# A change to a kernel

A Trainium2 kernel in Tile for eight cores. Each change is traced through the code before it is run; then its result is given, and at the end why.

## The inputs

From the reference program:

~~~python
kernel_name = 'mk_audio_tower_d1_tok_audfeat512_r4_ec619f'
~~~

The reference program's inputs, by name, type and shape, before any split over the cores:

~~~text
x: bfloat16 [32, 125, 64]
L0_tok_kernel: bfloat16 [9, 64, 128]
L0_tok_bias: bfloat16 [128]
L0_attn_Wk: bfloat16 [128, 128]
L0_attn_bk: bfloat16 [128]
L0_attn_Wv: bfloat16 [128, 128]
L0_attn_bv: bfloat16 [128]
L0_attn_Wq: bfloat16 [128, 128]
L0_attn_bq: bfloat16 [128]
L0_attn_Wo: bfloat16 [128, 128]
L0_attn_bo: bfloat16 [128]
L0_ffn_gate_w: bfloat16 [8, 128]
L0_ffn_base_w1: bfloat16 [8, 256, 128]
L0_ffn_spline_w1: bfloat16 [8, 256, 128, 8]
L0_ffn_scaler_w1: bfloat16 [8, 256, 128]
L0_ffn_base_w2: bfloat16 [8, 256, 128]
L0_ffn_spline_w2: bfloat16 [8, 256, 128, 8]
L0_ffn_scaler_w2: bfloat16 [8, 256, 128]
L0_ffn_base_w3: bfloat16 [8, 128, 256]
L0_ffn_spline_w3: bfloat16 [8, 128, 256, 8]
L0_ffn_scaler_w3: bfloat16 [8, 128, 256]
~~~

## The kernel

This version passes the check below.

~~~python
import contextlib
import numpy as np
import concourse.bass as bass
import concourse.tile as tile
from concourse import mybir
from concourse.kernels.custom_comms.mesh import tile_mesh_allgather_device
AF = mybir.ActivationFunctionType
OP = mybir.AluOpType
BF = mybir.dt.bfloat16
FH = mybir.dt.float16
F32 = mybir.dt.float32
I32 = mybir.dt.int32
U32 = mybir.dt.uint32
SH = ("core_a", "core_b", "hbm")
ALL = [list(range(8))]
T = 117
NB = 4
NT = T * NB
E = 8
P = 128
GR = ((0, 64), (64, 96), (96, 112), (112, 120), (120, 128))
def input_shard_spec():
    spec = {"x": (SH, None, None)}
    for w in ("1", "2", "3"):
        spec["L0_ffn_base_w" + w] = (SH, None, None)
        spec["L0_ffn_scaler_w" + w] = (SH, None, None)
        spec["L0_ffn_spline_w" + w] = (SH, None, None, None)
    return spec
def kernel(tc, ins, outs):
    nc = tc.nc
    out = outs[0]
    ctx = contextlib.ExitStack()
    with ctx:
        cst = ctx.enter_context(tc.sbuf_pool(name="cst", bufs=1))
        mw = ctx.enter_context(tc.sbuf_pool(name="mw", bufs=1))
        wstk = contextlib.ExitStack()
        ctx_c = contextlib.ExitStack()
        raw = wstk.enter_context(tc.sbuf_pool(name="raw", bufs=1))
        dp = ctx.enter_context(tc.tile_pool(name="dp", bufs=1, space=bass.MemoryType.DRAM))
        ps = ctx.enter_context(tc.psum_pool(name="ps", bufs=6))
        V = nc.vector
        A = nc.scalar
        G = nc.gpsimd
        PE = nc.tensor
        def psum(shape, dt=F32):
            return ps.tile(shape, dt, tag="ps", name="ps")
        ii = np.arange(T)
        dd = ii[None, :] - ii[:, None]
        mask_np = np.where(dd > 0, 0.1 * np.power(0.9, np.maximum(dd - 1, 0)), 0.0).astype(np.float32)
        cen_np = np.arange(10) - 4.5
        cols = [
            np.eye(P),
            np.pad(mask_np, ((0, P - T), (0, 0))),
            np.tile(np.arange(8)[None, :], (P, 1)),
            np.tile(cen_np[None, :], (P, 1)),
            np.tile(-cen_np[None, :], (P, 1)),
            np.zeros((P, 0)),
            np.zeros((P, 0)),
            np.tile(((7 - np.arange(8)) / 16.0)[None, :], (P, 1)),
            np.tile(np.repeat([lo + 1 for lo, _ in GR], E)[None, :], (P, 1)),
            np.tile(np.repeat([hi - lo for lo, hi in GR], E)[None, :], (P, 1)),
            np.tile(np.array([1e9, 1e9] + [hi - lo + 0.5 for lo, hi in GR] + [0.5])[None, :], (P, 1)),
        ]
        offs = np.cumsum([0] + [c.shape[1] for c in cols])
        ctab = nc.inline_tensor(np.ascontiguousarray(np.concatenate(cols, axis=1).astype(np.float32)))
        cp = cst.tile([P, int(offs[-1])], F32, name="cp")
        itab = nc.inline_tensor(np.concatenate([np.eye(P), np.tile(np.arange(1, 129)[None, :], (P, 1)),
                                                np.pad((dd > 0).astype(np.float32), ((0, P - T), (0, 0)))], axis=1).astype(mybir.dt.np(BF)))
        cb = cst.tile([P, 2 * P + T], BF, name="cb")
        A.dma_start(cb[:], itab[:, :])
        ident = cb[:, 0:P]
        iota1 = cb[:, P:2 * P]
        tri = cb[:T, 2 * P:]
        dw = np.arange(125)[:, None] - np.arange(T)[None, :]
        btab = nc.inline_tensor(((dw >= 0) & (dw < 9)).astype(np.float32))
        band = raw.tile([125, T], F32, name="band")
        def cc(i, p=P):
            return cp[:p, int(offs[i]):int(offs[i + 1])]
        identf = cc(0)
        dmask = cc(1, T)
        iota8 = cc(2)
        cen = cc(3)
        ncen = cc(4)
        ones = cst.tile([P, P], BF, name="ones")
        V.memset(ones[:], 1.0)
        warm = cst.tile([1, 1], F32, name="warm")
        A.activation(warm[:], ones[0:1, 0:1], AF.Silu)
        xd = [raw.tile([125, 2, 128], BF, name="xd%d" % i) for i in range(2)]
        for i in range(2):
            V.memset(xd[i][96:125, :, 64:128], 0.0)
            nc.sync.dma_start(xd[i][:, :, 0:64], ins["x"][2 * i:2 * i + 2].rearrange("b t c -> t b c"))
            A.dma_start(xd[i][0:124, :, 64:128], ins["x"][2 * i:2 * i + 2, 1:125, :].rearrange("b t c -> t b c"))
        kern = raw.tile([P, 4, 128], BF, name="kern")
        kern8 = raw.tile([64, 128], BF, name="kern8")
        kr = ins["L0_tok_kernel"]
        raw1 = raw.tile([P, 2, P, 8], BF, name="raw1")
        raw2 = raw.tile([P, 2, P, 8], BF, name="raw2")
        raw3 = raw.tile([P, 2, P, 8], BF, name="raw3")
        bs = [raw.tile([P, 2, P], BF, name="bs%d" % i) for i in range(3)]
        sc = [raw.tile([P, 2, P], BF, name="sc%d" % i) for i in range(3)]
        def small_w(eng, dst, nm, w, hf):
            src = ins["L0_ffn_%s_w%d" % (nm, w)][0]
            if w < 3:
                eng.dma_start(dst[:, hf], src[P * hf:P * hf + P])
            else:
                eng.dma_start(dst[:], src.rearrange("o (fh i) -> o fh i", i=P))
        S = nc.sync
        A.dma_start(kern8[:], kr[8])
        A.dma_start(band[:], btab[:, :])
        S.dma_start(kern[:], kr[0:8].rearrange("(j two) c f -> (two c) j f", two=2))
        for hf in range(2):
            sl = slice(P * hf, P * hf + P)
            small_w(S, sc[0], "scaler", 1, hf)
            S.dma_start(raw1[:, hf], ins["L0_ffn_spline_w1"][0, sl])
            small_w(S, sc[1], "scaler", 2, hf)
            S.dma_start(raw2[:, hf], ins["L0_ffn_spline_w2"][0, sl])
            small_w(S, bs[0], "base", 1, hf)
            small_w(S, bs[1], "base", 2, hf)
        S.dma_start(cp[:], ctab[:, :])
        small_w(S, sc[2], "scaler", 3, 0)
        small_w(S, bs[2], "base", 3, 0)
        S.dma_start(raw3[:], ins["L0_ffn_spline_w3"][0].rearrange("o (fh i) c -> o fh i c", i=P))
        tokb = raw.tile([T, 128], BF, name="tokb")
        bob = raw.tile([T, 128], BF, name="bob")
        wq_ = raw.tile([P, P], BF, name="wq_")
        wk_ = raw.tile([P, P], BF, name="wk_")
        wv_ = raw.tile([P, P], BF, name="wv_")
        wo_ = raw.tile([P, P], BF, name="wo_")
        bcol = raw.tile([P, 3], BF, name="bcol")
        gw = raw.tile([E, P], BF, name="gw")
        G.dma_start(tokb[:], ins["L0_tok_bias"][:].partition_broadcast(T))
        G.dma_start(bob[:], ins["L0_attn_bo"][:].partition_broadcast(T))
        G.dma_start(wk_[:], ins["L0_attn_Wk"][:, :])
        G.dma_start(wq_[:], ins["L0_attn_Wq"][:, :])
        G.dma_start(wv_[:], ins["L0_attn_Wv"][:, :])
        G.dma_start(wo_[:], ins["L0_attn_Wo"][:, :])
        for j, n in enumerate(("bk", "bq", "bv")):
            G.dma_start(bcol[:, j:j + 1], ins["L0_attn_" + n][:].unsqueeze(1))
        G.dma_start(gw[:], ins["L0_ffn_gate_w"][:, :])
        def small(n, shape, dt=F32):
            return cst.tile(shape, dt, name=n)
        HB = range(2)
        xT, pcs = [], []
        xsq = raw.tile([125, NB, 64], F32, name="xsq")
        xss = small("xss", [125, NB])
        for i in HB:
            sl = slice(2 * i, 2 * i + 2)
            V.tensor_tensor(xsq[:, sl], xd[i][:, :, 0:64], xd[i][:, :, 0:64], op=OP.mult)
            V.tensor_reduce(xss[:, sl], xsq[:, sl], axis=mybir.AxisListType.X, op=OP.add)
        for i in HB:
            pt = psum([P, 2, P], BF)
            for b in range(2):
                PE.transpose(pt[:, b, 0:125], xd[i][:, b], ident[:125, :125])
            xt_ = raw.tile([P, 2, 125], BF, name="xT%d" % i)
            V.tensor_copy(xt_[:], pt[:, :, 0:125])
            xT.append(xt_)
        wE = [cst.tile([P, E, 2, 9, P], BF, name="wE%d" % i) for i in range(2)]
        w3E = [cst.tile([P, E, 9, P], BF, name="w3E%d" % i) for i in range(2)]
        mW = [mw.tile([P, 2, 9, P], BF, name="mW%d" % i, tag="m%d" % i) for i in range(2)]
        mW3 = [mw.tile([P, 9, P], BF, name="mW3%d" % i, tag="n%d" % i) for i in range(2)]
        scT = [raw.tile([P, 2, P], BF, name="scT%d" % i) for i in range(3)]
        def prep_sc(w, js):
            n = len(js)
            pt = psum([P, 2, P], BF)
            for k, j in enumerate(js):
                PE.transpose(pt[:, k], sc[w][:, j], ident[:])
            A.copy(scT[w][:, js[0]:js[0] + n], pt[:, 0:n])
        def prep_bs(w, js):
            pt = psum([P, 2, P], BF)
            for k, j in enumerate(js):
                PE.transpose(pt[:, k], bs[w][:, j], ident[:])
            for k, j in enumerate(js):
                dst = mW[j][:, w, 8] if w < 2 else mW3[j][:, 8]
                A.copy(dst, pt[:, k])
        def prep_spline(w, j):
            src = (raw1, raw2, raw3)[w]
            pt = psum([P, 8, P], BF)
            for c in range(8):
                PE.transpose(pt[:, c], src[:, j, :, c], ident[:])
            dst = mW[j][:, w, 0:8] if w < 2 else mW3[j][:, 0:8]
            V.tensor_tensor(dst, pt[:], scT[w][:, j:j + 1].broadcast_to([P, 8, P]), op=OP.mult)
        cx = ctx_c.enter_context(tc.collective(replica_groups=ALL, shared_outs=[wE[0][:], wE[1][:], w3E[0][:], w3E[1][:]], sems=4))
        PAT = "R p w s o -> S p R w s o"
        pw = psum([T, NB])
        PE.matmul(pw[:], band[:], xss[:], start=True, stop=True)
        prep_sc(0, (0,))
        prep_spline(0, 0)
        prep_sc(1, (0,))
        prep_spline(1, 0)
        prep_bs(0, (0,))
        prep_bs(1, (0,))
        cx.remote_dma_broadcast_einops(wE[0][:], mW[0][:], remote_sem=cx.sems[0], repeat=PAT)
        for i in HB:
            pc = psum([T, 2, P])
            for b in range(2):
                for j in range(4):
                    PE.matmul(pc[:, b], xT[i][:, b, 2 * j:2 * j + T], kern[:, j], start=(j == 0), stop=False)
                PE.matmul(pc[:, b], xT[i][0:64, b, 8:8 + T], kern8[:], start=False, stop=True)
            pcs.append(pc)
        def rsqrt(y, x, tmp):
            V.tensor_scalar(y.bitcast(I32), x.bitcast(I32), -0.5, float(0x5f3759df), op0=OP.mult, op1=OP.add)
            for _ in range(2):
                V.tensor_tensor(tmp, y, y, op=OP.mult)
                V.scalar_tensor_tensor(tmp, tmp, -0.5, x, op0=OP.mult, op1=OP.mult)
                V.scalar_tensor_tensor(y, tmp, 1.5, y, op0=OP.add, op1=OP.mult)
        wr = small("wr", [T, NB])
        wsq = small("wsq", [T, NB])
        wt = small("wt", [T, NB])
        V.tensor_scalar(wsq[:], pw[:], 1e-30, None, op0=OP.max)
        rsqrt(wr[:], wsq[:], wt[:])
        V.scalar_tensor_tensor(wt[:], wr[:], -1e-7, wr[:], op0=OP.mult, op1=OP.mult)
        V.tensor_tensor(wr[:], wr[:], wt[:], op=OP.add)
        V.tensor_scalar(wr[:], wr[:], 1.0, 1.0 / (1.0 + 1e-7), op0=OP.min, op1=OP.mult)
        h, hbo, th1 = [], [], []
        for i in HB:
            t_ = raw.tile([T, 2, P], F32, name="th1_%d" % i)
            for b in range(2):
                A.activation(t_[:, b], pcs[i][:, b], AF.Tanh, scale=wr[:, 2 * i + b:2 * i + b + 1])
            th1.append(t_)
        for i in HB:
            h_ = raw.tile([T, 2, P], F32, name="h%d" % i)
            V.tensor_tensor(h_[:], th1[i][:], tokb[:].unsqueeze(1).broadcast_to([T, 2, P]), op=OP.add)
            V.tensor_scalar(h_[:], h_[:], 0.0, None, op0=OP.max)
            h.append(h_)
        def layernorm(dsts, srcs, n):
            mvs, rss = [], []
            for i in HB:
                st = small("st%s%d" % (n, i), [T, 2, 6])
                mv = small("mv%s%d" % (n, i), [T, 2, 2])
                rs = small("rs%s%d" % (n, i), [T, 2])
                for b in range(2):
                    V.bn_stats(st[:, b], srcs[i][:, b])
                for b in range(2):
                    V.bn_aggr(mv[:, b], st[:, b])
                ve = small("ve%s%d" % (n, i), [T, 2])
                tm = small("tm%s%d" % (n, i), [T, 2])
                V.tensor_scalar(ve[:], mv[:, :, 1], 1e-5, None, op0=OP.add)
                rsqrt(rs[:], ve[:], tm[:])
                mvs.append(mv)
                rss.append(rs)
            for i in HB:
                for b in range(2):
                    V.tensor_scalar(dsts[i][:, b], srcs[i][:, b], mvs[i][:, b, 0:1], rss[i][:, b:b + 1],
                                    op0=OP.subtract, op1=OP.mult)
        xn = [raw.tile([T, 2, P], BF, name="xn%d" % i) for i in HB]
        layernorm(xn, h, "1")
        for i in HB:
            hb_ = raw.tile([T, 2, P], F32, name="hbo%d" % i)
            G.tensor_tensor(hb_[:], h[i][:], bob[:].unsqueeze(1).broadcast_to([T, 2, P]), op=OP.add)
            hbo.append(hb_)
        prep_sc(0, (1,))
        prep_spline(0, 1)
        prep_sc(1, (1,))
        prep_spline(1, 1)
        prep_bs(0, (1,))
        prep_bs(1, (1,))
        cx.remote_dma_broadcast_einops(wE[1][:], mW[1][:], remote_sem=cx.sems[1], repeat=PAT)
        prep_sc(2, (0, 1))
        prep_bs(2, (0, 1))
        for j in range(2):
            prep_spline(2, j)
            cx.remote_dma_broadcast_einops(w3E[j][:], mW3[j][:], remote_sem=cx.sems[2 + j], repeat="R p s o -> S p R s o")
        for i, dst in enumerate((wE[0], wE[1], w3E[0], w3E[1])):
            cx.wait_inc(cx.sems[i], 16, acquire=[dst[:]])
        ctx_c.close()
        wvT = raw.tile([P, P], BF, name="wvT")
        wvo = raw.tile([P, P], BF, name="wvo")
        bvo = raw.tile([1, P], BF, name="bvo")
        gwT = raw.tile([P, E], F32, name="gwT")
        pt = psum([P, P], BF)
        PE.transpose(pt[:], wv_[:], ident[:])
        A.copy(wvT[:], pt[:])
        pt = psum([P, P])
        PE.matmul(pt[:], wvT[:], wo_[:], start=True, stop=True)
        A.copy(wvo[:], pt[:])
        pt = psum([1, P])
        PE.matmul(pt[:], bcol[:, 2:3], wo_[:], start=True, stop=True)
        A.copy(bvo[:], pt[:])
        pt = psum([P, E], BF)
        PE.transpose(pt[:], gw[:], ident[:E, :E])
        V.tensor_copy(gwT[:], pt[:])
        xnT, kT, qT, vo, sT = [], [], [], [], []
        for i in HB:
            pt = psum([P, 2, P], BF)
            for b in range(2):
                PE.transpose(pt[:, b, 0:T], xn[i][:, b], ident[:T, :T])
            t_ = raw.tile([P, 2, T], BF, name="xnT%d" % i)
            A.copy(t_[:], pt[:, :, 0:T])
            xnT.append(t_)
        for i in HB:
            pk = psum([P, 2, T])
            PE.matmul(pk[:], wk_[:], xnT[i][:], start=True, stop=True)
            pq = psum([P, 2, T])
            PE.matmul(pq[:], wq_[:], xnT[i][:], start=True, stop=True)
            k_ = raw.tile([P, 2, T], BF, name="kT%d" % i)
            q_ = raw.tile([P, 2, T], BF, name="qT%d" % i)
            A.activation(k_[:], pk[:], AF.Identity, bias=bcol[:, 0:1])
            V.tensor_scalar(q_[:], pq[:], bcol[:, 1:2], None, op0=OP.add)
            kT.append(k_)
            qT.append(q_)
        for i in HB:
            pS = psum([T, 2, T])
            for b in range(2):
                PE.matmul(pS[:, b], kT[i][:, b], qT[i][:, b], start=True, stop=True)
            s_ = raw.tile([T, 2, T], BF, name="sT%d" % i)
            V.tensor_tensor(s_[:], pS[:], dmask.unsqueeze(1).broadcast_to([T, 2, T]), op=OP.mult)
            sT.append(s_)
            pv = psum([T, 2, P])
            for b in range(2):
                PE.matmul(pv[:, b], xnT[i][:, b], wvo[:], start=True, stop=False)
                PE.matmul(pv[:, b], ones[0:1, 0:T], bvo[:], start=False, stop=True)
            v_ = raw.tile([T, 2, P], BF, name="vo%d" % i)
            A.copy(v_[:], pv[:])
            vo.append(v_)
        acc = raw.tile([T, NB, P], F32, name="acc")
        h2 = [acc[:, 2 * i:2 * i + 2] for i in HB]
        for i in HB:
            pa = psum([T, 2, P])
            for b in range(2):
                PE.matmul(pa[:, b], sT[i][:, b], vo[i][:, b], start=True, stop=True)
            V.tensor_tensor(h2[i], pa[:], hbo[i][:], op=OP.add)
        hd = dp.tile([NT, P], F32, name="hd")
        ghd = dp.tile([NT, 2], F32, name="ghd")
        nc.sync.dma_start(hd[:].rearrange("(b t) f -> t b f", b=NB), acc[:])
        acc2 = cst.tile([T, NB, P], F32, name="acc2")
        nc.sync.dma_start(acc2[:], hd[:].rearrange("(p j) f -> p j f", j=NB))
        ghp = cst.tile([T, NB, 2], F32, name="ghp")
        xt = [raw.tile([T, 2, P], F32, name="xt%d" % i) for i in HB]
        layernorm(xt, h2, "2")
        xtT = raw.tile([P, NB, T], F32, name="xtT")
        xv16 = cst.tile([P, NB, T], FH, name="xv16")
        xb = cst.tile([P, NB, T], BF, name="xb")
        lg = small("lg", [T, NB, E])
        for i in HB:
            sl = slice(2 * i, 2 * i + 2)
            pt = psum([P, 2, T])
            for b in range(2):
                PE.transpose(pt[:, b], xt[i][:, b], identf[:T, :T])
            A.activation(xv16[:, sl], pt[:], AF.Copy, scale=2.5)
            V.tensor_copy(xtT[:, sl], pt[:])
            A.activation(xb[:, sl], pt[:], AF.Silu)
        pg = psum([T, NB, E])
        for b in range(NB):
            PE.matmul(pg[:, b], xtT[:, b], gwT[:], start=True, stop=True)
        xtb = cst.tile([T, NB, P], BF, name="xtb")
        for i in HB:
            G.tensor_copy(xtb[:, 2 * i:2 * i + 2], xt[i][:])
        wstk.close()
        wk = ctx.enter_context(tc.sbuf_pool(name="wk", bufs=2, reuse_waits="tile"))
        xs = wk.tile([P, 8, NT], FH, name="xs", bufs=1)
        gfm = wk.tile([P, 5, 8, 2, 64], FH, name="gfm", bufs=1)
        gbm = wk.tile([P, 5, 2, 64], BF, name="gbm", bufs=1)
        lstk = contextlib.ExitStack()
        wl = lstk.enter_context(tc.sbuf_pool(name="wl", bufs=4, reuse_waits="tile"))
        ys = [ps.tile([T, NB, P], F32, tag="y%d" % k, name="y%d" % k, bufs=1) for k in range(2)]
        SQ6 = float(6.0 ** -0.5)
        SQ46 = float((4.0 / 6.0) ** 0.5)
        U16 = mybir.dt.uint16
        EPE = mybir.EngineType.PE
        EDV = mybir.EngineType.DVE
        RS = OP.subtract
        class Basis:
            def __init__(self, pool, v16, c0, nci, nact, n):
                self.v16, self.c0, self.nci, self.nact = v16, c0, nci, nact
                self.t, self.a, self.a2, self.s2 = [pool.tile([P, nci, n], FH, name=tg) for tg in ("bt", "ba", "ba2", "bs2")]
            def abs(self):
                absact(self.t, self.v16, self.c0, self.nact)
            def pre(self):
                absdve(self.t, self.v16, self.c0, self.nact, self.nci)
                V.tensor_scalar(self.a[:], self.t[:], 2.0, 2.0, op0=OP.min, op1=RS)
                V.tensor_scalar(self.t[:], self.t[:], 1.0, 1.0, op0=OP.min, op1=RS)
            def sq(self):
                A.activation(self.a2[:], self.a[:], AF.Square, scale=SQ6)
                A.activation(self.s2[:], self.t[:], AF.Square, scale=SQ46)
            def out(self, eng, dst):
                eng.tensor_tensor(dst, self.s2[:], self.a2[:], op=RS)
            def cube(self):
                V.tensor_tensor(self.a2[:], self.a2[:], self.a[:], op=OP.mult)
                V.tensor_tensor(self.s2[:], self.s2[:], self.t[:], op=OP.mult)
        def absact(t, v16, c0, nact):
            for c in range(nact):
                A.activation(t[:, c], v16, AF.Abs, bias=ncen[:, c0 + c:c0 + c + 1])
        def absdve(t, v16, c0, nact, nci):
            for c in range(nact, nci):
                V.tensor_scalar(t[:, c], v16, cen[:, c0 + c:c0 + c + 1], None, op0=RS)
            if nact < nci:
                ti = t[:, nact:].bitcast(U16)
                V.tensor_scalar(ti, ti, 0x7fff, None, op0=OP.bitwise_and)
        cnt = small("cnt", [P, E])
        c8 = small("c8", [P, E])
        ci8 = small("ci8", [P, E], U32)
        top = small("top", [T, NB, E])
        tix = small("tix", [T, NB, E], U32)
        sel = small("sel", [T, NB, E], BF)
        idx = small("idx", [T, NB, 2])
        hif = small("hif", [P, E])
        gd = small("gd", [T, NB, 1])
        nn = small("nn", [T, NB, 2])
        oh = small("oh", [T, NB, 2, E])
        ohs = small("ohs", [T, NB, E], BF)
        csp = small("csp", [T, NB, E], BF)
        eq5 = small("eq5", [P, 5, E])
        tb5 = small("tb5", [P, 5, E])
        base_e = small("base_e", [P, E])
        size_e = small("size_e", [P, E])
        posw = small("posw", [T, NB, E])
        val = small("val", [T, NB, E])
        poh = small("poh", [T, NB, 2, E])
        slot = small("slot", [T, NB, 2])
        ovf = small("ovf", [1, E], I32)
        ovn = small("ovn", [1, 1], I32)
        gh = small("gh", [T, NB, 2])
        gu = small("gu", [T, NB, 2])
        hreg = []
        prp = []
        i8b = cc(2, T).unsqueeze(1).broadcast_to([T, NB, E])
        def bE(x):
            return x[:T].unsqueeze(1).broadcast_to([T, NB, E])
        def gate_top():
            V.tensor_copy(lg[:], pg[:])
            for b in range(NB):
                V.max(top[:, b], lg[:, b])
            V.tensor_tensor(sel[:], lg[:], top[:, :, 1:2].broadcast_to([T, NB, E]), op=OP.is_ge)
        def gate_count():
            pcn = psum([P, E])
            for b in range(NB):
                PE.matmul(pcn[:], ones[:T, :], sel[:, b], start=(b == 0), stop=(b == NB - 1))
            return pcn
        def gate_rank(pcn):
            V.tensor_tensor(cnt[:], pcn[:], cc(7), op=OP.add)
            V.max(c8[:], cnt[:])
            V.max_index(ci8[:], c8[:], cnt[:])
            for k in range(2):
                hreg.append(nc.values_load(ci8[0:1, k:k + 1], engines=[EPE, EDV], min_val=0, max_val=7))
        def fillers():
            for b in range(NB):
                yield V.max_index(tix[:, b], top[:, b], lg[:, b])
            V.tensor_tensor(gd[:], top[:, :, 1:2], top[:, :, 0:1], op=RS)
            A.activation(gd[:], gd[:], AF.Tanh, scale=0.5)
            yield V.tensor_copy(idx[:], tix[:, :, 0:2])
            yield V.tensor_copy(hif[:], ci8[:])
            yield V.tensor_tensor(oh[:], cc(2, T).unsqueeze(1).unsqueeze(1).broadcast_to([T, NB, 2, E]),
                                  idx[:].unsqueeze(3).broadcast_to([T, NB, 2, E]), op=OP.is_equal)
            yield V.tensor_scalar(nn[:, :, 0:1], gd[:], -0.5, 0.5, op0=OP.mult, op1=OP.add)
            yield V.tensor_scalar(nn[:, :, 1:2], gd[:], 0.5, 0.5, op0=OP.mult, op1=OP.add)
            yield V.tensor_tensor(ohs[:], oh[:, :, 0], oh[:, :, 1], op=OP.add)
            yield V.tensor_tensor(eq5[:], hif[:, 2:7].unsqueeze(2).broadcast_to([P, 5, E]),
                                  iota8.unsqueeze(1).broadcast_to([P, 5, E]), op=OP.is_equal)
            for b in range(1, NB):
                yield V.tensor_tensor(csp[:, b], csp[:, b - 1], ohs[:, b - 1], op=OP.add)
            pr = psum([T, NB, E])
            PE.matmul(pr[:], tri[:], ohs[:], start=True, stop=False)
            PE.matmul(pr[:], ones[:T, :T], csp[:], start=False, stop=True)
            yield V.tensor_tensor(tb5[:], eq5[:], cc(8).rearrange("p (r e) -> p r e", e=E), op=OP.mult)
            yield V.tensor_reduce(base_e[:], tb5[:].rearrange("p r e -> p e r"), axis=mybir.AxisListType.X, op=OP.add)
            yield V.tensor_tensor(tb5[:], eq5[:], cc(9).rearrange("p (r e) -> p r e", e=E), op=OP.mult)
            yield V.tensor_reduce(size_e[:], tb5[:].rearrange("p r e -> p e r"), axis=mybir.AxisListType.X, op=OP.add)
            yield V.tensor_copy(posw[:], pr[:])
            for k in range(2):
                yield V.scalar_tensor_tensor(gu[:, :, k], idx[:, :, 0], hif[:T, k:k + 1], nn[:, :, 0], op0=OP.is_equal, op1=OP.mult)
                yield V.scalar_tensor_tensor(gh[:, :, k], idx[:, :, 1], hif[:T, k:k + 1], nn[:, :, 1], op0=OP.is_equal, op1=OP.mult)
            yield V.tensor_tensor(val[:], posw[:], bE(base_e), op=OP.add)
            yield V.tensor_tensor(posw[:], posw[:], bE(size_e), op=OP.is_lt)
            yield V.scalar_tensor_tensor(gh[:], gh[:], -1.0, gu[:], op0=OP.mult, op1=RS)
            yield V.tensor_tensor(val[:], val[:], posw[:], op=OP.mult)
            yield V.tensor_tensor(ovf[:], c8[0:1], cc(10, 1), op=OP.is_gt)
            yield V.tensor_tensor(poh[:], oh[:], val[:].unsqueeze(2).broadcast_to([T, NB, 2, E]), op=OP.mult)
            yield V.tensor_reduce(ovn[:], ovf[:], axis=mybir.AxisListType.X, op=OP.max)
            yield V.tensor_reduce(slot[:], poh[:], axis=mybir.AxisListType.X, op=OP.add)
        fl = fillers()
        def fill(n):
            for _ in range(n):
                next(fl, None)
        xbf = xb[:].rearrange("p b t -> p (b t)")
        xvf = xv16[:].rearrange("p b t -> p (b t)")
        def l1mm(pps, tasks, s, first, last):
            for ti, (reg, ob) in enumerate(tasks):
                for w in range(2):
                    PE.matmul(pps[ti][w][:], wE[ob][:, bass.ds(reg, 1), w, s, :].rearrange("p a o -> p (a o)"),
                              xs[:, s] if s < 8 else xbf, start=first, stop=last)
        def l1ev(pp, ob, i):
            hv = mw.tile([P, NT], F32, name="hv", tag="n%d" % i)
            hv16 = wk.tile([P, NT], FH, name="hv16")
            t1 = wk.tile([P, NT], F32, name="t1", bufs=1)
            A.activation(t1[:], pp[0][:], AF.Copy, scale=2.5)
            V.tensor_tensor(hv[:], t1[:], pp[1][:], op=OP.mult)
            V.tensor_scalar(hv16[:], hv[:], -6.0, 6.0, op0=OP.max, op1=OP.min)
            return hv, hv16
        def w3prep(reg, fh, par):
            wp = mw.tile([P, 13, P], BF, name="wp", tag="m%d" % par)
            wt = wt_pool.tile([P, 10, P], FH, name="wt", bufs=1)
            wq = wt_pool.tile([P, 10, P], BF, name="wq", bufs=2)
            V.memset(wp[:, 0:2], 0.0)
            V.memset(wp[:, 10:12], 0.0)
            V.tensor_copy(wp[:, 2:10].unsqueeze(1), w3E[fh][:, bass.ds(reg, 1), 0:8])
            V.tensor_scalar(wp[:, 12:13], w3E[fh][:, bass.ds(reg, 1), 8], -1.0, None, op0=OP.mult)
            G.tensor_tensor(wt[:], wp[:, 0:10], wp[:, 2:12], op=OP.add)
            G.tensor_tensor(wt[:], wt[:], wp[:, 1:11], op=RS)
            G.tensor_tensor(wq[:], wt[:], wp[:, 1:11], op=RS)
            return wp, wq
        def every4(f, j):
            return f.rearrange("p (t j) -> p j t", j=NB)[:, j]
        class L3:
            def __init__(self, y, hvs, ws, nacts, first, last):
                self.y, self.hvs, self.first, self.last = y, hvs, first, last
                self.wp, self.wq = ws
                self.s, self.q = [None, None], [None, None]
                self.nacts = nacts
            def silu(self):
                self.hb = wk.tile([P, NT], BF, name="hb")
                A.activation(self.hb[:], self.hvs[0][:], AF.Silu, scale=0.4)
            def abs(self, g):
                self.s[g] = wt_pool.tile([P, 5, NT], FH, name="ts", bufs=3)
                self.q[g] = wt_pool.tile([P, 5, NT], FH, name="tq", bufs=3)
                absact(self.s[g], self.hvs[1][:], 5 * g, self.nacts[g])
            def pre(self, g):
                s_ = self.s[g]
                absdve(s_, self.hvs[1][:], 5 * g, self.nacts[g], 5)
                V.tensor_scalar(s_[:], s_[:], 1.0, 1.0, op0=OP.min, op1=RS)
            def sq(self, g):
                A.activation(self.q[g][:], self.s[g][:], AF.Square, scale=SQ6)
            def cube(self, g):
                V.tensor_tensor(self.q[g][:], self.q[g][:], self.s[g][:], op=OP.mult)
            def mm(self, lhs, w, first, fin):
                for b in range(NB):
                    PE.matmul(self.y[:, b], every4(lhs, b), w, start=(first and b == 0), stop=(fin and b == NB - 1))
            def mm0(self):
                self.mm(self.hb[:], self.wp[:, 12], self.first, False)
            def tents(self, g):
                for c in range(5):
                    ci = 5 * g + c
                    if 1 <= ci <= 8:
                        self.mm(self.s[g][:, c], self.wp[:, 1 + ci], False, False)
            def cubes(self, g):
                fin = self.last and g == 1
                for b in range(NB):
                    for c in range(5):
                        PE.matmul(self.y[:, b], every4(self.q[g][:, c], b), self.wq[:, 5 * g + c], start=False,
                                  stop=(fin and b == NB - 1 and c == 4))
        def addy(y, g, dst=None):
            for b in range(NB):
                V.scalar_tensor_tensor((dst or acc2)[:, b], y[:, b], g(b), acc2[:, b], op0=OP.mult, op1=OP.add)
        SETS = [0, 1, 1, 1, 1]
        def cold_zero():
            G.memset(gbm[:, 1:].rearrange("p g h w -> p (g h w)").bitcast(F32), 0.0)
            for gi in range(1, 5):
                G.memset(gfm[:, gi].rearrange("p s h w -> p (s h w)").bitcast(F32), 0.0)
        def cold_gates():
            for k, g_ in enumerate((Gs, Gb)):
                for b in range(NB):
                    V.tensor_scalar(g_[:, b], iota1[:T], slot[:, b, k:k + 1], nn[:, b, k:k + 1], op0=OP.is_equal, op1=OP.mult)
            V.tensor_tensor(Gs[:], Gs[:], Gb[:], op=OP.add)
            V.tensor_scalar(Gb[:], Gs[:], 0.0, None, op0=OP.is_gt)
        def cold_gather():
            px = psum([P, P])
            for b in range(NB):
                PE.matmul(px[:], xtb[:, b], Gb[:, b], start=(b == 0), stop=(b == NB - 1))
            A.activation(gx16[:], px[:], AF.Copy, scale=2.5)
            for gi, (lo, hi) in enumerate(GR):
                o = 64 * SETS[gi]
                A.activation(gbm[:, gi, 0, lo - o:hi - o], px[:, lo:hi], AF.Silu)
            ppt = psum([64, 2, NB, P], BF)
            for st_ in range(2):
                for b in range(NB):
                    PE.transpose(ppt[:, st_, b, 0:T], Gs[:, b, 64 * st_:64 * st_ + 64], ident[:T, :T])
            A.copy(PT[:], ppt[:, :, :, 0:T])
        def cold_write(f, half):
            for gi, (lo, hi) in enumerate(GR):
                o = 64 * SETS[gi]
                V.tensor_tensor(gfm[:, gi, :, half, lo - o:hi - o], f.s2[:, :, lo:hi], f.a2[:, :, lo:hi], op=RS)
        def cold_l1(ob):
            p1 = psum([64, 2, 2, P])
            for gi in range(5):
                for s in (8, 0, 1, 2, 3, 4, 5, 6, 7):
                    PE.matmul(p1[:, SETS[gi]], gfm[:, gi, s, 0, :] if s < 8 else gbm[:, gi, 0, :],
                              wE[ob][:, bass.ds(cregs[gi], 1), :, s, :].rearrange("p a w o -> p (a w) o"),
                              start=(gi == 0 and s == 8), stop=(gi == 4 and s == 7))
            return p1
        def cold_ev(p1, ob):
            t1 = wk.tile([64, 2, P], F32, name="ct1", tag="t1", bufs=1)
            A.activation(t1[:], p1[:, :, 0], AF.Copy, scale=2.5)
            V.tensor_tensor(hg[:, :, ob], t1[:], p1[:, :, 1], op=OP.mult)
        def cold_mid():
            pT = psum([P, 2, 2, 64])
            for ob in range(2):
                for st_ in range(2):
                    PE.transpose(pT[:, ob, st_], hg[:, st_, ob], identf[:64, :64])
            V.tensor_scalar(chv16[:].rearrange("p a (s w) -> p a s w", s=2), pT[:], -6.0, 6.0, op0=OP.max, op1=OP.min)
            for gi, (lo, hi) in enumerate(GR):
                o = 64 * SETS[gi]
                A.activation(gbm[:, gi, :, lo - o:hi - o], pT[:, :, SETS[gi], lo - o:hi - o], AF.Silu, scale=0.4)
        def cold_l3():
            p3 = psum([64, 2, P])
            for gi in range(5):
                for fh in range(2):
                    for s in (8, 0, 1, 2, 3, 4, 5, 6, 7):
                        PE.matmul(p3[:, SETS[gi]], gfm[:, gi, s, fh, :] if s < 8 else gbm[:, gi, fh, :],
                                  w3E[fh][:, bass.ds(cregs[gi], 1), s, :].rearrange("p a o -> p (a o)"),
                                  start=(gi == 0 and fh == 0 and s == 8), stop=(gi == 4 and fh == 1 and s == 7))
            yc = wk.tile([64, 2, P], BF, name="yc", bufs=1)
            A.copy(yc[:], p3[:])
            p5 = psum([T, NB, P])
            for b in range(NB):
                for st_ in range(2):
                    PE.matmul(p5[:, b], every4(PT[:, st_].rearrange("s b t -> s (b t)"), b), yc[:, st_], start=(st_ == 0), stop=(st_ == 1))
            return p5
        def basis(g):
            return Basis(wl, xvf, 1 + 2 * g, 2, (2, 1, 1, 1)[g], NT)
        def bout(f, g, eng):
            f.out(eng, xs[:, 2 * g:2 * g + 2])
        V.memset(csp[:, 0], 0.0)
        f0, f1 = basis(0), basis(1)
        f0.abs()
        f1.abs()
        gate_top()
        pcn = gate_count()
        f0.pre()
        f0.sq()
        gate_rank(pcn)
        T01 = [(hreg[0], 0), (hreg[1], 0)]
        pps = [[psum([P, NT]) for _ in range(2)] for _ in range(2)]
        l1mm(pps, T01, 8, True, False)
        f2 = basis(2)
        f2.abs()
        f1.pre()
        f1.sq()
        f0.cube()
        bout(f0, 0, G)
        f3 = basis(3)
        f3.abs()
        fill(4)
        f2.pre()
        f2.sq()
        f1.cube()
        bout(f1, 1, G)
        l1mm(pps, T01, 0, False, False)
        l1mm(pps, T01, 1, False, False)
        f3.pre()
        f3.sq()
        f2.cube()
        bout(f2, 2, V)
        l1mm(pps, T01, 2, False, False)
        l1mm(pps, T01, 3, False, False)
        f3.cube()
        bout(f3, 3, V)
        l1mm(pps, T01, 4, False, False)
        l1mm(pps, T01, 5, False, False)
        l1mm(pps, T01, 6, False, False)
        l1mm(pps, T01, 7, False, True)
        lstk.close()
        wt_pool = ctx.enter_context(tc.sbuf_pool(name="wt", bufs=1, reuse_waits="tile"))
        Gs = wt_pool.tile([T, NB, P], BF, name="Gs")
        Gb = wt_pool.tile([T, NB, P], BF, name="Gb")
        PT = wt_pool.tile([64, 2, NB, T], BF, name="PT")
        gx16 = wt_pool.tile([P, P], FH, name="gx16")
        hg = wt_pool.tile([64, 2, 2, P], F32, name="hg")
        chv16 = wt_pool.tile([P, 2, P], FH, name="chv16")
        def l1all(k):
            pp = [[psum([P, NT]) for _ in range(2)]]
            for si, s_ in enumerate((8, 0, 1, 2, 3, 4, 5, 6, 7)):
                l1mm(pp, [(hreg[k], 1)], s_, si == 0, si == 8)
            return pp[0]
        cold_zero()
        hv0 = l1ev(pps[0], 0, 0)
        hv1 = l1ev(pps[1], 0, 1)
        pp2 = l1all(0)
        pp3 = l1all(1)
        fill(99)
        nc.sync.dma_start(ghd[:].rearrange("(b t) k -> t b k", b=NB), gh[:])
        nc.sync.dma_start(ghp[:], ghd[:].rearrange("(p j) k -> p j k", j=NB))
        NA = (3, 3)
        t0 = L3(ys[0], hv0, w3prep(hreg[0], 0, 0), NA, True, False)
        t0.abs(0)
        cold_gates()
        t0.silu()
        cold_gather()
        t0.pre(0)
        t0.sq(0)
        cf = Basis(wt_pool, gx16[:], 1, 8, 4, P)
        cf.abs()
        cf.pre()
        cf.sq()
        t0.abs(1)
        t0.cube(0)
        cf.cube()
        cold_write(cf, 0)
        t0.mm0()
        t0.tents(0)
        cregs = [nc.values_load(ci8[0:1, k:k + 1], engines=[EPE], min_val=0, max_val=7) for k in range(2, 7)]
        t0.pre(1)
        t0.sq(1)
        c1 = cold_l1(0)
        t0.cube(1)
        t0.tents(1)
        t1_ = L3(ys[1], hv1, w3prep(hreg[1], 0, 1), NA, True, False)
        t1_.abs(0)
        t1_.silu()
        t0.cubes(0)
        t1_.pre(0)
        t1_.sq(0)
        cold_ev(c1, 0)
        c1 = cold_l1(1)
        t0.cubes(1)
        t1_.abs(1)
        t1_.cube(0)
        t1_.mm0()
        t1_.tents(0)
        t1_.pre(1)
        t1_.sq(1)
        hv2 = l1ev(pp2, 1, 0)
        cold_ev(c1, 1)
        cold_mid()
        cg = Basis(wt_pool, chv16[:, 0], 1, 8, 4, P)
        cg.abs()
        t1_.cube(1)
        cg.pre()
        cg.sq()
        t1_.tents(1)
        t1_.cubes(0)
        t1_.cubes(1)
        cg.cube()
        cold_write(cg, 0)
        cg = Basis(wt_pool, chv16[:, 1], 1, 8, 4, P)
        cg.abs()
        cg.pre()
        cg.sq()
        t2 = L3(ys[0], hv2, w3prep(hreg[0], 1, 0), NA, False, True)
        t2.abs(0)
        t2.silu()
        t2.pre(0)
        t2.sq(0)
        cg.cube()
        cold_write(cg, 1)
        t2.abs(1)
        t2.cube(0)
        t2.mm0()
        t2.tents(0)
        p5 = cold_l3()
        t2.cubes(0)
        t2.pre(1)
        t2.sq(1)
        hv3 = l1ev(pp3, 1, 1)
        t3 = L3(ys[1], hv3, w3prep(hreg[1], 1, 1), NA, False, True)
        t3.silu()
        t3.abs(0)
        t2.cube(1)
        t2.tents(1)
        t2.cubes(1)
        t3.pre(0)
        t3.sq(0)
        t3.abs(1)
        V.tensor_tensor(acc2[:], acc2[:], p5[:], op=OP.add)
        t3.cube(0)
        t3.mm0()
        t3.tents(0)
        t3.cubes(0)
        t3.pre(1)
        t3.sq(1)
        addy(ys[0], lambda b: ghp[:, b, 0:1])
        t3.cube(1)
        t3.tents(1)
        t3.cubes(1)
        res = cst.tile([T, NB, P], BF, name="res")
        addy(ys[1], lambda b: ghp[:, b, 1:2], res)
        allr = wE[0][:T].rearrange("p e w s o -> p (e w s o)")[:, 0:E * NB * P].rearrange("p (r b f) -> p r b f", r=E, b=NB)
        fin = ctx.enter_context(tc.collective(replica_groups=ALL, shared_outs=[allr], sems=1))
        ova = nc.values_load(ovn[0:1, 0:1], min_val=0, max_val=1)
        with tc.If(ova > 0):
            og = small("og", [T, NB, 2])
            ogr = small("ogr", [T, NB])
            ogt = small("ogt", [T, NB])
            er = small("er", [P, 1])
            ogp = small("ogp", [T, NB])
            addy(ys[1], lambda b: ghp[:, b, 1:2])
            V.tensor_tensor(poh[:], oh[:], posw[:].unsqueeze(2).broadcast_to([T, NB, 2, E]), op=OP.mult)
            V.tensor_reduce(og[:], poh[:], axis=mybir.AxisListType.X, op=OP.add)
            V.tensor_scalar(og[:], og[:], -1.0, 1.0, op0=OP.mult, op1=OP.add)
            V.tensor_tensor(og[:], og[:], nn[:], op=OP.mult)
            with tc.For_i(2, 8) as it:
                fr = nc.values_load(ovf[0:1, bass.ds(it, 1)], min_val=0, max_val=1)
                with tc.If(fr > 0):
                    reg = nc.values_load(ci8[0:1, bass.ds(it, 1)], engines=[EPE, EDV], min_val=0, max_val=7)
                    V.tensor_copy(er[:], hif[:, bass.ds(it, 1)])
                    V.scalar_tensor_tensor(ogr[:], idx[:, :, 0], er[:T, 0:1], og[:, :, 0], op0=OP.is_equal, op1=OP.mult)
                    V.scalar_tensor_tensor(ogt[:], idx[:, :, 1], er[:T, 0:1], og[:, :, 1], op0=OP.is_equal, op1=OP.mult)
                    V.scalar_tensor_tensor(ogr[:], ogr[:], -1.0, ogt[:], op0=OP.mult, op1=RS)
                    for ob in range(2):
                        pp = [[psum([P, NT]) for _ in range(2)]]
                        for si, s_ in enumerate((8, 0, 1, 2, 3, 4, 5, 6, 7)):
                            l1mm(pp, [(reg, ob)], s_, si == 0, si == 8)
                        tt = L3(ys[0], l1ev(pp[0], ob, ob), w3prep(reg, ob, ob), (2, 2), ob == 0, ob == 1)
                        tt.silu()
                        tt.mm0()
                        for g in range(2):
                            tt.abs(g)
                            tt.pre(g)
                            tt.sq(g)
                            tt.tents(g)
                            tt.cube(g)
                            tt.cubes(g)
                    nc.sync.dma_start(ghd[:, 0:1].rearrange("(b t) k -> t (b k)", b=NB), ogr[:])
                    nc.sync.dma_start(ogp[:], ghd[:, 0:1].rearrange("(p j) k -> p (j k)", j=NB))
                    addy(ys[0], lambda b: ogp[:, b:b + 1])
            V.tensor_copy(res[:], acc2[:])
        fin.remote_dma_broadcast_einops(allr, res[:], remote_sem=fin.sems[0], repeat="R p b f -> S p R b f")
        fin.wait_inc(fin.sems[0], 16, acquire=[allr])
        nc.sync.dma_start(out[:, :, :].rearrange("b t f -> (b t) f").rearrange("(r p j) f -> p r j f", r=E, j=NB), allr)
~~~

## The check

Each version is built for the chip and then run in the instruction-level simulator with its race detector on. The run must end, and the outputs must be finite and agree with the reference within bounds. A version can fail by a data race, a semaphore race, a deadlock, NaN or inf, wrong values, a read of memory that it has not written, or a refusal by the build. The simulator fills memory that was never written with NaN and refuses most reads of bytes that still belong to an earlier tile. Tile gives a tile its slot at its first write; tiles of one tag take their slots in the order in which the code first writes them, while other ready work may be reordered; a deadlock over slots is found when the kernel is built.

## Change 1, to the kernel above

~~~diff
--- before.py
+++ after.py
@@ -312,7 +312,7 @@
             v_ = raw.tile([T, 2, P], BF, name="vo%d" % i)
             A.copy(v_[:], pv[:])
             vo.append(v_)
-        acc = raw.tile([T, NB, P], F32, name="acc")
+        acc = cst.tile([T, NB, P], F32, name="acc")
         h2 = [acc[:, 2 * i:2 * i + 2] for i in HB]
         for i in HB:
             pa = psum([T, 2, P])
@@ -322,8 +322,6 @@
         hd = dp.tile([NT, P], F32, name="hd")
         ghd = dp.tile([NT, 2], F32, name="ghd")
         nc.sync.dma_start(hd[:].rearrange("(b t) f -> t b f", b=NB), acc[:])
-        acc2 = cst.tile([T, NB, P], F32, name="acc2")
-        nc.sync.dma_start(acc2[:], hd[:].rearrange("(p j) f -> p j f", j=NB))
         ghp = cst.tile([T, NB, 2], F32, name="ghp")
         xt = [raw.tile([T, 2, P], F32, name="xt%d" % i) for i in HB]
         layernorm(xt, h2, "2")
@@ -483,7 +481,8 @@
             hv16 = wk.tile([P, NT], FH, name="hv16")
             t1 = wk.tile([P, NT], F32, name="t1", bufs=1)
             A.activation(t1[:], pp[0][:], AF.Copy, scale=2.5)
-            V.tensor_tensor(hv[:], t1[:], pp[1][:], op=OP.mult)
+            V.tensor_tensor(hv[:].rearrange("p (j t) -> p j t", j=NB), t1[:].rearrange("p (t j) -> p j t", j=NB),
+                            pp[1][:].rearrange("p (t j) -> p j t", j=NB), op=OP.mult)
             V.tensor_scalar(hv16[:], hv[:], -6.0, 6.0, op0=OP.max, op1=OP.min)
             return hv, hv16
         def w3prep(reg, fh, par):
@@ -523,7 +522,7 @@
                 V.tensor_tensor(self.q[g][:], self.q[g][:], self.s[g][:], op=OP.mult)
             def mm(self, lhs, w, first, fin):
                 for b in range(NB):
-                    PE.matmul(self.y[:, b], every4(lhs, b), w, start=(first and b == 0), stop=(fin and b == NB - 1))
+                    PE.matmul(self.y[:, b], lhs[:, b * T:b * T + T], w, start=(first and b == 0), stop=(fin and b == NB - 1))
             def mm0(self):
                 self.mm(self.hb[:], self.wp[:, 12], self.first, False)
             def tents(self, g):
@@ -535,7 +534,7 @@
                 fin = self.last and g == 1
                 for b in range(NB):
                     for c in range(5):
-                        PE.matmul(self.y[:, b], every4(self.q[g][:, c], b), self.wq[:, 5 * g + c], start=False,
+                        PE.matmul(self.y[:, b], self.q[g][:, c, b * T:b * T + T], self.wq[:, 5 * g + c], start=False,
                                   stop=(fin and b == NB - 1 and c == 4))
         def addy(y, g, dst=None):
             for b in range(NB):
@@ -666,6 +665,8 @@
         pp2 = l1all(0)
         pp3 = l1all(1)
         fill(99)
+        acc2 = acc
+        nc.sync.dma_start(acc2[:], hd[:].rearrange("(p j) f -> p j f", j=NB))
         nc.sync.dma_start(ghd[:].rearrange("(b t) k -> t b k", b=NB), gh[:])
         nc.sync.dma_start(ghp[:], ghd[:].rearrange("(p j) k -> p j k", j=NB))
         NA = (3, 3)
~~~

### Trace

1. The hunks in order.
 - `acc` moves from pool `raw` to pool `cst`; shape stays [117,4,128] F32.
 - The separate `cst` tile `acc2` and its early load from `hd` go.
 - `l1ev` writes `hv` in a permuted order, reading `t1` (SBUF) and `pp[1]` (PSUM) through strided views.
 - `L3.mm` takes `lhs[:, b * T:b * T + T]` in place of `every4(lhs, b)`.
 - `L3.cubes` takes `self.q[g][:, c, b * T:b * T + T]` likewise.
 - After `fill(99)`: `acc2 = acc`, and the load from `hd` into it on the sync queue.

2. Space. `cst` loses `acc2` (4·128·4 = 2048 bytes per partition) and gains `acc` of the same size; `raw` shrinks by 2048. `hv` keeps 468·4 = 1872 bytes under tag `n0`/`n1`, below the 9·128·2 = 2304 of `mW3`. Nothing grows.

3. Is the name `acc2` bound before its first read? `addy` reads it as a closure variable, at call time. After the load itself, the first use in issue order is `V.tensor_tensor(acc2[:], acc2[:], p5[:], op=OP.add)`, then `addy(ys[0], ...)`; both follow `acc2 = acc`. Bound in time.

4. Does the late load overwrite `acc` while something still needs the old bytes? Writers: `V.tensor_tensor(h2[i], pa[:], hbo[i][:], op=OP.add)` for i = 0, 1, which fill columns 0-1 and 2-3. Readers: the store `nc.sync.dma_start(hd[:].rearrange("(b t) f -> t b f", b=NB), acc[:])`, and `layernorm(xt, h2, "2")` through `bn_stats` and `tensor_scalar`. No later line uses `h2`. All these accesses come before the load in the code, on one tile, so Tile records write-after-read edges from Vector and from the store.

5. Is the sync queue alone trusted for store then load? The Trainium skill's DMA page says that two DMAs on one engine are not ordered and that the completion semaphore is what orders them. Here `hd` is a tile of pool `dp`, written by the store and read by the load, so a read-after-write dependency gives that wait. It also covers the store's read of `acc`. The load itself reads DRAM and writes SBUF, so it does not overlap itself.

6. Could the wait at the head of the sync queue make a cycle? The load waits for the layernorm readers and the `hd` store, which need nothing from `ghd`, `ghp` or later work. The `ghd` store behind it waits for `gh`, from Vector fillers. No edge returns to the load; `acc` is the only tile of its name in `cst` and awaits no slot. No cycle.

7. Does the load put the right tokens in place? `hd` row n = b·117+t. The view `"(p j) f -> p j f"` puts row 4p+j at partition p, column block j. This is the removed load unchanged, merely later. So `acc2[p, j]` is token 4p+j.

8. Does `hv` agree with the new slices? The source view `"p (t j) -> p j t"` at (j,t) reads column 4t+j; the target view writes column j·117+t. Trips: j=0,t=0: 0 to 0. j=1,t=0: 1 to 117. j=2,t=58: 234 to 292. j=3,t=116: 467 to 467. A bijection over 468 columns, so all of `hv` is written. Slice b then holds tokens 4t+b for t = 0..116, exactly what `every4` chose.

9. Does any consumer of `hv` keep the old order? `hv16` is an elementwise clamp of `hv`; `silu` makes `hb` from `hvs[0]`; `abs`, `pre`, `sq` and `cube` act per column on `hvs[1]`. `mm0`, `tents` and `cubes` all use the new slices. The overflow loop builds `L3(ys[0], l1ev(...))` with the same functions. The remaining `every4` acts on `PT`, whose columns come from `Gs` in (b t) order, not from `hv`. Every path is consistent.

10. Are the operands legal? The multiply has three [128,4,117] views; later dims step inside a partition, with one PSUM input, as the PSUM page allows. F32 steps are 16 bytes on the sources, within the 1872-byte row of one bank. `hv` does not alias `t1`. The stationary slices start at 0, 234, 468 and 702 bytes, multiples of 2 as the SBUF page requires; the last ends at 936, the row's end. Shape [128,117] gives 117 output partitions, matching `ys`. Start and stop flags are untouched.

11. PSUM traffic: `pp[1]` is read whole, after its last `l1mm` with `stop` set, and both banks keep their tile dependencies. No new cross-engine pair appears.

12. No fault remains. The riskiest access is the late load over `acc`; the shared `acc` and `hd` tiles, with the waits Tile derives from their access history, close it. The permutation of step 8 preserves values and the sum order. The forecast is a pass.

Verdict before the run: it passes the check (chance of passing: 94 in 100).

### Result

The version passed the check.

## Why change 1 passed

A near version deadlocked:

~~~text
concourse.bass_interp.DeadlockException: Deadlock detected!
Tile acc2_815 (needed by I-816, InstDMACopy from kernel.py::669) is waiting for a slot of tag 'xs' of pool 'wk' (bufs=1); all of that tag's slots are held by xs_547.
If the tiles on a line above must be live at the same time, raise bufs= for their tag or give some of them another tag.
Core 0, ins I-1552, InstTensorTensor from kernel.py::753 deadlocked waiting for instruction I-816, InstDMACopy from kernel.py::669 to complete in instruction I-1552
Core 0, ins I-1599, InstTensorScalarPtr from kernel.py::541 deadlocked waiting for instruction I-1552, InstTensorTensor from kernel.py::753 to complete in instruction I-1599
[cut]
~~~

From that version to this one:

~~~diff
--- before.py
+++ after.py
@@ -346,5 +346,5 @@
         wstk.close()
         wk = ctx.enter_context(tc.sbuf_pool(name="wk", bufs=2, reuse_waits="tile"))
-        xs = wk.tile([P, 8, NT], FH, name="xs", tag="xs", bufs=1)
+        xs = wk.tile([P, 8, NT], FH, name="xs", bufs=1)
         gfm = wk.tile([P, 5, 8, 2, 64], FH, name="gfm", bufs=1)
         gbm = wk.tile([P, 5, 2, 64], BF, name="gbm", bufs=1)
@@ -666,5 +666,5 @@
         pp3 = l1all(1)
         fill(99)
-        acc2 = wk.tile([T, NB, P], F32, name="acc2", tag="xs", bufs=1)
+        acc2 = acc
         nc.sync.dma_start(acc2[:], hd[:].rearrange("(p j) f -> p j f", j=NB))
         nc.sync.dma_start(ghd[:].rearrange("(b t) k -> t b k", b=NB), gh[:])
~~~

The easiest place to break is the home of the late load. `acc2 = acc` takes an existing tile, so it needs no new slot. The store to `hd` and the `layernorm(xt, h2, "2")` reads of `acc` are all earlier in the code, and none of them needs anything from after the load.

The near version wrote `acc2 = wk.tile([T, NB, P], F32, name="acc2", tag="xs", bufs=1)`. Its message says that `acc2_815` waits for the only slot of tag 'xs', held by `xs_547`. In the code `xs` is not finished after the main `l1mm` calls: `l1mm(pp, [(reg, ob)], s_, si == 0, si == 8)` inside `with tc.If(ova > 0):` reads it again. That branch, and `addy` before it, come after `V.tensor_tensor(acc2[:], acc2[:], p5[:], op=OP.add)`, likely I-1552, which waits for the load I-816. So the slot is freed only after work that needs the new tile: a cycle.

The deciding rule, from the message and the check's text, is that a tile gets its slot at its first write and waits while a live tile holds it. The `hv` reordering is a separate matter: 4t+j goes to 117j+t, and the contiguous slices restore the choice that `every4` made.

The trace in hindsight. Step 6 decided it: "`acc` is the only tile of its name in `cst` and awaits no slot" is just what the near version lost. Steps 7 to 9 recount correctly: 234 to 292 and 467 to 467, and `every4` remains only on `PT`.

Step 10 is false in part: "start at 0, 234, 468 and 702 bytes" and "the last ends at 936, the row's end" hold for `hb` only. For `s` and `q`, FH tiles of shape [128,5,468], the starts are 936c plus those numbers, and the last slice ends at 4680. All are still even, so the conclusion stands. The pass settles the order and value doubts of steps 5 to 9 in the simulator, for the paths that these inputs take; on a chip, not run.

To carry over. When a buffer is moved into another tile's memory, find the old tile's last reader in the whole code, a rarely taken overflow branch included, and check that it does not come after work that needs the new contents.
